# A change to a kernel

A Trainium2 kernel in raw Bass. Each change is traced through the code before it is run; then its result is given, and at the end why.

## The inputs

From the reference program:

~~~python
kernel_name = 'mk_gnn_resnorm_d4_gnn_r64_7ea764'
~~~

The reference program's inputs, by name, type and shape:

~~~text
x: float32 [50000, 96]
src: int32 [25000]
dst: int32 [25000]
edge_attr_17: float32 [25000, 17]
L0_gnn_W1: float32 [96, 17]
L0_gnn_b1: float32 [96]
L0_gnn_W2: float32 [96, 96]
L0_gnn_b2: float32 [96]
L0_gnn_Ws: float32 [96, 96]
L0_gnn_bs: float32 [96]
L0_gnn_Wn: float32 [96, 96]
L0_gnn_bn: float32 [96]
L3_gnn_W1: float32 [96, 96]
L3_gnn_b1: float32 [96]
L3_gnn_W2: float32 [96, 96]
L3_gnn_b2: float32 [96]
L3_gnn_prelu_a: float32 [96]
~~~

## The kernel

This version passes the check below. Parts that the changes do not touch are left out, as marked.

~~~python
from contextlib import ExitStack
import concourse.bass as bass
import numpy as np
from concourse import mybir
fp32 = mybir.dt.float32
bf16 = mybir.dt.bfloat16
i32 = mybir.dt.int32
ALU = mybir.AluOpType
ACT = mybir.ActivationFunctionType
AXX = mybir.AxisListType.X
N, E, D, ED = 50000, 25000, 96, 17
P = 128
U = 4
NT = -(-E // P)
GE = P * U
NGP = NT // U
NI = NGP
GF = E // GE
REST = E - GF * GE
CH = NT // 2
PAD = 65000.0
BIG = 1 << 20
TR = P * NT
LO = 256
HP = 98
NODES = HP * 2 * LO
MAGIC = 12582912.0
MF = 8
F_IN, F_OUT, F_SSTART, F_PD, F_L1 = range(5)
R_KEY, R_COL, R_CE, R_L1, R_CR, R_IC, R_OWN = range(7)
RG = 7
RO = 3
RA, RB, RW, RM = 2, 3, 2, 4
LAG = 12
HALF, FIRST = 25, 2
RECORDS_AT, SUMS_AHEAD = NGP, 3
# ... lines 37 to 42 stand in the diff
LOT_SENT = {"smooth": tuple((p, 0) for p in range(1, 16)) + ((15, 49),) * 2, "conv1": ((0, 49),) * 2}
LOT_LOADED = {"smooth": tuple((p, 42) for p in range(15)) + ((15, 12), (15, 24)), "conv1": ((0, 8), (0, 20))}
AHEAD = 60
EPS = 1e-5
GD = U * D
NP_ = 125
NJ = N // NP_
ZROWS = LO
K1, K2 = 10, 16
BETA = 0.9
THETA = BETA ** K1 + 0.1 * sum(BETA ** i for i in range(K1))
KAP = 1.0 + 0.1 / THETA
ROOTS = {
    "x1": (1.0, EPS),
    "x2": (1.0 + EPS / KAP ** 2, (EPS / KAP) ** 2),
    "x3": (1.0 + EPS * (KAP ** 2 + EPS) / (2 * KAP) ** 2, EPS ** 3 / (2 * KAP) ** 2),
    "twice": (1.0 + EPS / 4, EPS ** 2 / 4),
}
def slots_of(flat):
    return flat.rearrange("(g p u) -> p g u", p=P, u=U)
def by_group(x):
    return x.rearrange("p (g u) -> p g u", u=U)
def rows_of(table, g):
    return table[g * GE:(g + 1) * GE, :].rearrange("(p u) d -> p (u d)", u=U)
class Signal:
    def __init__(self, sem, first):
        self.sem, self.at = sem, first
class Chain:
    def __init__(self, eng, sem):
        self.eng, self.sem, self.n = eng, sem, 0
    def __call__(self, instruction):
        self.n += 1
        instruction.then_inc(self.sem, 1)
        self.eng.wait_ge(self.sem, self.n)
class Tail:
    def __init__(self, prog, s):
        nc = prog.nc
        self.p, self.nc = prog, nc
        nodes, slots = [("nodes", n) for n in range(NJ // U)], [("slots", n) for n in range(NGP)]
        self.jobs = nodes[:AHEAD] + slots + nodes[AHEAD:]
        self.count = len(self.jobs)
        def tmp(n, shape):
            return s.enter_context(nc.sbuf_tensor(f"tail_{n}", shape, fp32))
        self.X = tmp("x", [P, GD])
        self.xt = [tmp(f"xt{k}", [D, GE]) for k in range(2)]
        self.up, self.down = tmp("up", [D, GE]), tmp("down", [D, GE])
        self.Y = [tmp(f"y{k}", [P, GD]) for k in range(2)]
        self.H = tmp("h", [P, GD])
        self.stat, self.mv = tmp("stat", [P, U * 6]), tmp("mv", [P, U * 2])
        self.sc, self.of = ([tmp(f"{n}{k}", [P, U]) for k in range(2)] for n in ("sc", "of"))
        self.mean = tmp("mean", [P, U])
        names = ("landed", "lifted", "rect1", "rect2", "merged1", "merged2", "h1_kept", "h1_stored", "inner", "stats",
                 "rooted", "inverted", "normed")
        (self.landed, self.lifted, self.rect1, self.rect2, self.merged1, self.merged2, self.h1_kept, self.h1_stored,
         self.inner, self.stats, self.rooted, self.inverted, self.normed) = (prog.sem(f"tail_{n}") for n in names)
        self.stored = [prog.sem(f"tail_stored{k}") for k in range(2)]
# ... lines 99 to 151 left out
    def seen(self, eng, n, offset):
# ... lines 153 to 155 left out
        stepped = self.p.shared("pass_stepped")
# ... lines 157 to 161 left out
    def h1_before(self, n):
        return sum(self.slots(k) for k in range(n))
# ... lines 164 to 304 left out
class Program:
    def __init__(self, nc, ctx, ins, out):
        self.nc, self.ctx, self.i, self.out = nc, ctx, ins, out
        self.counters, self.fresh, self.locals = {}, [], []
        self.filled = [self.sem(f"group_filled{r}") for r in range(RG)]
        self.groups = 0
    def sem(self, name):
        return self.ctx.enter_context(self.nc.semaphore(name))
# ... lines 313 to 320 left out
    def shared(self, name, dma=False, pool_dma=False):
        if name not in self.counters:
            self.counters[name] = Signal(self.sem(name), 0 if pool_dma else 16 if dma else 1)
            if not pool_dma:
                self.fresh.append(self.counters[name])
        return self.counters[name]
# ... lines 327 to 330 left out
    def fills(self, q):
        return self.filled[(self.groups + q) % RG]
    def full(self, q):
        return 16 * U * ((self.groups + q) // RG + 1)
    def dram(self, name, shape, dt=fp32):
        return self.nc.dram_tensor(name, shape, dt).ap()
    def build(self):
# ... lines 338 to 395 left out
        self.lot_in, self.lot_out = ([self.sem(f"lot_{n}{k}") for k in range(2)] for n in ("in", "out"))
# ... lines 397 to 521 left out
    def count_edges(self):
# ... lines 523 to 526 left out
        with ExitStack() as s:
# ... lines 528 to 577 left out
            def _(pool):
# ... lines 579 to 601 left out
                for t in range(NT):
# ... lines 603 to 609 left out
                    if t % U == 0 and g >= RG:
                        pool.wait_ge(self.fills(g), self.full(g - RG))
# ... lines 612 to 614 left out
                    ).then_inc(self.fills(g), 16)
# ... lines 616 to 658 left out
            def _(dve):
# ... lines 660 to 719 left out
                def gate(n):
                    dve.wait_ge(G["product"], n + 1)
                    dve.wait_ge(self.fills(n), self.full(n))
# ... lines 723 to 918 left out
    def node_records(self):
        nc = self.nc
        with ExitStack() as s:
            def tmp(name, shape, dt=fp32):
                return s.enter_context(nc.sbuf_tensor(name, shape, dt))
            M = 2 * LO
            deg = [tmp(f"deg{k}", [HP, M]) for k in range(2)]
            cum, end, place, mask = (tmp(n, [HP, M]) for n in ("cum", "end", "place", "mask"))
# ... lines 927 to 950 left out
            def _(dve):
# ... lines 952 to 954 left out
                for k in range(2):
# ... lines 956 to 961 left out
                    link(nc.vector.tensor_scalar(end[:, :], cum[:, :], off[:, 0:1], -1.0, ALU.add, ALU.add))
                    link(nc.vector.tensor_single_scalar(mask[:, :], deg[k][:, :], 0.5, op=ALU.is_gt))
                    if k == 0:
                        link(nc.vector.scalar_tensor_tensor(out=place[:, :], in0=end[:, :], scalar=float(ZROWS),
# ... lines 966 to 968 left out
                    else:
                        link(nc.vector.tensor_mul(record[:, :, F_PD], end[:, :], mask[:, :]))
                    link(nc.vector.tensor_copy(record[:, :, (F_OUT, F_IN)[k]], deg[k][:, :]))
                    if k == 0:
                        link(nc.vector.scalar_tensor_tensor(out=record[:, :, F_SSTART], in0=end[:, :], scalar=1.0,
                                                            in1=deg[k][:, :], op0=ALU.add, op1=ALU.subtract))
                dve.sem_inc(made, 1)
            @block.sync
            def _(sp):
                sp.wait_ge(made, 1)
                sp.dma_start(self.meta.rearrange("(p m) f -> p (m f)", p=HP),
                             record[:, :, :].rearrange("p m f -> p (m f)")).then_inc(stored, 16)
                sp.wait_ge(stored, 16)
    def prepare(self):
        nc, i = self.nc, self.i
        T = self.T
        rows_in = self.XM[:, :].rearrange("p (t c) -> p t c", c=D + MF)
        with ExitStack() as s:
            def tmp(name, shape, dt=fp32):
                return s.enter_context(nc.sbuf_tensor(name, shape, dt))
            ms, md = tmp("meta_s", [P, NT, MF]), rows_in[:, :, D:D + MF]
            halves = slice(0, HALF * U), slice(HALF * U, NT)
            work = [[tmp(f"work{k}{n}", [P, h.stop - h.start])[:, :] for n in range(9)] for k, h in enumerate(halves)]
            record, row = tmp("edge_record", [P, NT, MF]), tmp("record_row", [P, NT], i32)
            blank = tmp("blank_record", [TR + U - E, MF])
            xt = [tmp(f"prep_xt{k}", [D + 2, GE]) for k in range(2)]
            at_ = [tmp(f"prep_at{k}", [D, GE]) for k in range(2)]
            MR = 3
            masks = [tmp(f"prep_mask{k}", [D, GE], bf16) for k in range(MR)]
            stat = tmp("prep_stat", [P, U * 6])
            mv = tmp("prep_mv", [P, U * 2])
            mean = [tmp(f"prep_mean{k}", [P, U]) for k in range(2)]
            sc, of = ([tmp(f"prep_{n}{k}", [P, 2 * U]) for k in range(2)] for n in ("scale", "shift"))
            S = {n: self.local(f"prep_{n}") for n in (
                "blanked", "made", "inner", "const", "roots", "rooted", "scanned", "stepped", "acopied", "aadded",
                "astats", "arooted", "ascaled", "anormed", "astored", "blank_stored", "joined")}
            masked = [self.local(f"prep_masked{k}") for k in range(MR)]
            cont = tmp("cont_s", [P, NT], bf16)
            none = tmp("none_s", [1, 1], bf16)
            seg = tmp("seg_c", [P, NT]), tmp("seg_e", [P, NT])
            got, after = ms, record
            key = got[:, :, R_KEY]
            got_in, linked = self.local("order_landed"), self.local("order_linked")
            def cols(x, g):
                return x[:, g * GD:(g + 1) * GD]
            def own(g):
                return rows_in[:, g * U:(g + 1) * U, 0:D]
            def by_row(x):
                return x.rearrange("p (u d) -> p u d", d=D)
            def scattered(eng):
                for q in range(3 * NGP - RG, 3 * NGP):
                    eng.wait_ge(self.fills(q), self.full(q))
            stage = s.enter_context(ExitStack())
            block = stage.enter_context(nc.Block())
            @block.gpsimd
            def _(pool):
                self.start(pool)
                for k, (index, of, into) in enumerate(((self.src_i, self.meta, ms), (self.dst_i, self.both_t, rows_in))):
                    if k:
# ... lines 1028 to 1035 stand in the diff
                                in_offset=bass.IndirectOffsetOnAxis(ap=index[:, t:t + 1], axis=0),
                            ).then_inc(self.fills(q), 16)
                pool.wait_ge(S["blank_stored"], 16)
                for g in range(NGP):
# ... lines 1040 to 1046 stand in the diff
                            out=self.rec[0:TR, :], out_offset=bass.IndirectOffsetOnAxis(ap=row[:, t:t + 1], axis=0),
                            in_=record[:, t, :], in_offset=None, bounds_check=TR - 1,
                            oob_is_err=False).then_inc(self.fills(q), 16)
                scattered(pool)
            @block.sync
            def _(sp):
                sp.wait_ge(S["blanked"], 1)
                sp.dma_start(self.rec[E:TR + U, :], blank[:, :]).then_inc(S["blank_stored"], 16)
                with nc.allow_non_contiguous_dma(reason="eight numbers of each row"):
                    sp.dma_start(self.both_t[:, D:D + MF], self.meta[0:N, :]).then_inc(S["joined"], 16)
                def load_mask(g):
                    if g >= MR:
                        sp.wait_ge(S["scanned"], g - MR + 1)
                    sp.dma_start(masks[g % MR][:, :], self.mask_d[g * GE:(g + 1) * GE].partition_broadcast(D)
                                 ).then_inc(masked[g % MR], 16)
                def order_in():
                    scattered(sp)
                    for to, k in ((got, 0), (after, 1)):
                        sp.dma_start(to[:, :, :].rearrange("p (g u) f -> p g (u f)", u=U),
                                     self.rec[k:k + TR, :].rearrange("(g p u) f -> p g (u f)", p=P, u=U)).then_inc(got_in, 16)
                def order_out():
                    sp.wait_ge(linked, 1)
                    with nc.allow_non_contiguous_dma(reason="four numbers of each partition"):
                        sp.dma_start(slots_of(self.mask_s[1:TR + 1]), by_group(cont[:, :])).then_inc(self.order_masked, 16)
                with nc.allow_non_contiguous_dma(reason="one number"):
                    sp.dma_start(self.mask_s[0:1].rearrange("(p u) -> p u", p=1), none[:, :]).then_inc(self.order_masked, 16)
                for g in range(NGP + 5):
                    if g < NGP:
                        load_mask(g)
                    if g == RECORDS_AT:
                        order_in()
                    if g == RECORDS_AT + 4:
                        order_out()
                    m = g - 5
                    if 0 <= m < NGP:
                        sp.wait_ge(S["anormed"], m + 1)
                        sp.dma_start(rows_of(self.x1t, m), cols(T, m)).then_inc(S["astored"], 16)
                        sp.dma_start(by_row(rows_of(self.tab2, m)), own(m)).then_inc(S["astored"], 16)
                sp.wait_ge(S["astored"], 32 * NGP)
            @block.tensor
            def _(pe):
                def turn_messages(g):
                    if g >= 2:
                        pe.wait_ge(S["scanned"], g - 1)
                    for u in range(U):
                        last = nc.tensor.transpose(self.bank[g % 2][0:D, u:GE:U], T[:, (g * U + u) * D:(g * U + u + 1) * D],
                                                   self.ident[:, :])
                    return last
                def turn_own(g):
                    q = NGP + g
                    pe.wait_ge(self.fills(q), self.full(q))
                    if g >= 2:
                        pe.wait_ge(S["acopied"], g - 1)
                    for u in range(U):
                        last = nc.tensor.transpose(self.bank[2 + g % 2][0:D, u * P:(u + 1) * P],
                                                   rows_in[:, g * U + u, 0:D], self.ident[:, :])
# ... lines 1103 to 1122 left out
            def _(act):
                a_ = nc.scalar
                def root(n, r, second, spread, done):
# ... lines 1126 to 1129 left out
                    a_.activation(sc[k][0:r, U:2 * U], var, ACT.Sqrt, bias=self.eps[second][0:r, :],
                                  scale=ROOTS[second][0]).then_inc(done, 1)
# ... lines 1132 to 1159 left out
            def _(dve):
# ... lines 1161 to 1186 left out
                def sums(g):
                    dve.wait_ge(S["stepped"], g + 3)
                    x = cols(T, g)
                    link(v.scalar_tensor_tensor(out=by_row(x), in0=by_row(self.bank[4 + g % 2][:, 0:GD]), scalar=0.0,
                                                in1=own(g), op0=ALU.max, op1=ALU.add))
# ... lines 1192 to 1208 left out
                for g in range(NGP + 3):
                    if g in (0, FIRST):
                        part = g // FIRST
                        landed = NGP + (NGP if part else HALF)
                        for q in range(landed - RG, landed):
                            dve.wait_ge(self.fills(q), self.full(q))
# ... lines 1215 to 1233 left out
            done, self.locals = self.locals, []
            @block.gpsimd
            def _(pool):
                for handle in done:
# ... lines 1238 to 1251 left out
        self.locals = done
# ... lines 1253 to 1265 left out
        dve.sem_inc(S["roots"], 1)
        link(v.memset(record[:, h, :], 0.0))
        link(v.tensor_single_scalar(fl, self.src_f[:, h], float(N), op=ALU.is_lt))
        link(v.tensor_add(rank, ms[:, h, F_SSTART], self.cnt[:, h]))
        link(v.scalar_tensor_tensor(out=rank, in0=rank, scalar=float(-BIG), in1=fl, op0=ALU.add, op1=ALU.mult))
        link(v.tensor_scalar(row[:, h], rank, float(BIG), None, ALU.add))
        link(v.tensor_single_scalar(fl, ms[:, h, F_IN], 0.5, op=ALU.is_gt))
        link(v.tensor_scalar(b, ms[:, h, F_L1], float(TR - ZROWS), None, ALU.add))
        link(v.tensor_copy(self.first_i[:, h], b))
        link(v.tensor_tensor(out=a, in0=ms[:, h, F_PD], in1=b, op=ALU.subtract))
        link(v.tensor_mul(a, a, fl))
        link(v.tensor_add(a, a, b))
        link(v.tensor_copy(self.l3[:, h], a))
        for k in range(2):
            link(v.scalar_tensor_tensor(out=b, in0=fl, scalar=float((2 + k) * TR), in1=a, op0=ALU.mult, op1=ALU.add))
            link(v.tensor_copy(self.l2[k][:, h], b))
        link(v.tensor_scalar(b, self.src_f[:, h], float(N - 1), float(TR), ALU.min, ALU.add))
        link(v.tensor_tensor(out=a, in0=ms[:, h, F_PD], in1=b, op=ALU.subtract))
        link(v.tensor_mul(a, a, fl))
        link(v.tensor_tensor(out=record[:, h, R_OWN], in0=a, in1=b, op=ALU.add))
        link(v.tensor_single_scalar(fl, md[:, h, F_OUT], 0.5, op=ALU.is_gt))
        link(v.tensor_scalar(a, md[:, h, F_L1], float(TR - ZROWS), None, ALU.add))
        link(v.tensor_tensor(out=a, in0=a, in1=md[:, h, F_PD], op=ALU.subtract))
        link(v.tensor_mul(a, a, fl))
        link(v.tensor_tensor(out=self.own2[:, h], in0=a, in1=md[:, h, F_PD], op=ALU.add))
        link(v.tensor_copy(record[:, h, R_KEY], self.src_f[:, h]))
        link(v.tensor_copy(record[:, h, R_COL], md[:, h, F_PD]))
        link(v.tensor_copy(record[:, h, R_L1], md[:, h, F_L1]))
        dve.wait_ge(S["rooted"], part + 1)
        link(v.reciprocal(self.dinv_e[:, h], ra))
        link(v.reciprocal(self.dinv_d[:, h], rb))
        link(v.tensor_single_scalar(self.root_d[:, h], rb, 1.0 / 9.0, op=ALU.mult))
        link(v.tensor_tensor(out=self.both[:, h], in0=self.dinv_d[:, h], in1=self.root_d[:, h], op=ALU.add))
        link(v.tensor_copy(record[:, h, R_IC], rc))
        link(v.reciprocal(re, re))
        link(v.tensor_single_scalar(record[:, h, R_CR], re, BETA, op=ALU.mult))
        link(v.reciprocal(rd, rd))
        link(v.tensor_copy(record[:, h, R_CE], rd))
    def passes(self, name, mode):
        nc, i = self.nc, self.i
        K = {"power": K1, "smooth": K2}.get(mode, 1)
        power, smooth, conv = mode == "power", mode == "smooth", mode in ("conv1", "conv2")
        out_rows = mode == "conv2"
        looped = not conv
        tables = {"power": self.tab1, "smooth": self.tab2}.get(mode)
        table_at = 2 * TR if smooth else ZROWS
        first = {"power": self.x1t[:, :], "smooth": self.tab2[0:2 * TR, :], "conv1": self.x3t, "conv2": self.h1t}[mode]
        index0 = {"power": self.col_i, "smooth": self.first_i}.get(mode, self.l3)
        later = self.l1 if power else self.l2
        segments = self.mask_s if power else self.mask_d
        before = {"power": self.col_c, "smooth": self.dinv_e}[mode] if looped else None
        names = ("scaled", "stepped", "scanned", "summed", "made", "ready", "kept", "inner", "stats", "rooted",
                 "inverted", "normed", "copied", "active")
        sig = {n: self.shared(f"pass_{n}") for n in names}
        (scaled, stepped, scanned, summed, made, ready, kept, inner, stats, rooted, inverted, normed, copied,
         active) = (sig[n] for n in names)
        stored = [self.shared(f"pass_stored{r}", True) for r in range(RO)]
        masked = [self.shared(f"pass_masked{r}", True) for r in range(RM)]
        ended = self.shared("pass_ended", True)
        sent = self.shared("pass_sent", pool_dma=True)
        T, XS = self.T, self.XS
        updates = (K - 1) * NGP
        own = NGP * smooth
        final = K - 1
        steps_of = NGP + (5 if conv else 1)
        late = 1 if conv else 0
        def back_at(g):
            return g + 2 if g + 2 < NGP else g + 1
        def backs(g):
            return [j for j in range(max(0, g - 2), min(g, NGP)) if back_at(j) == g]
        def updated(g):
            return [j for j in range(max(0, g - 3), min(g, NGP)) if back_at(j) + 1 == g]
        def step(eng, p, g):
            eng.wait_ge(stepped.sem, stepped.at + p * steps_of + g + 1)
        def step_back(eng, q):
            step(eng, q // NGP, back_at(q % NGP))
        def group(x, g):
            return x[:, g * GD:(g + 1) * GD]
        def a_bank(q):
            return self.bank[q % RA]
        def b_bank(q):
            return self.bank[RA + q % RB]
        def tile(b, t):
            return b[:, t % U * D:(t % U + 1) * D]
        def stores_before(r, n):
            return len(range(r, n, RO))
        with ExitStack() as s:
            def tmp(n, shape, dt=fp32):
                return s.enter_context(nc.sbuf_tensor(f"{name}_{n}", shape, dt))
            G = [tmp(f"g{r}", [P, GD]) for r in range(RG)]
            O = [tmp(f"o{r}", [P, GD]) for r in range(RO)]
            W = [tmp(f"w{r}", [D, GE]) for r in range(RW)]
            masks = [tmp(f"m{r}", [D, GE], bf16) for r in range(RM)]
            if smooth:
                split = self.sem("own_split")
            if power:
                own_landed = self.sem("own_landed")
            if conv:
                Z, zt, H = ([tmp(f"{n}{k}", sh) for k in range(2)] for n, sh in (("z", [P, GD]), ("zt", [D + 1, GE]),
                                                                               ("h", [P, GD])))
                zones, weight = self.sem(f"{name}_ones"), self.v1 if mode == "conv1" else self.v2
            if not conv or out_rows:
                stat, mv = tmp("stat", [P, U * 6]), [tmp(f"mv{k}", [P, U * 2]) for k in range(2)]
                s1, o1, s2, o2 = ([tmp(f"{n}{k}", [P, U]) for k in range(SR)] for n in ("s1", "o1", "s2", "o2"))
            tails = self.tails if looped else None
            lots_before = len(LOT_SENT["smooth"]) if conv else 0
            lots_sent, lots_loaded = LOT_SENT.get(mode, ()), LOT_LOADED.get(mode, ())
            block = s.enter_context(nc.Block())
            def background(kind, eng, p, g):
                if tails and 1 <= g <= SLOTS and p < final:
                    tails.turn(kind, eng, (p + (K1 - 1) * smooth) * SLOTS + g - 1)
            def landed(eng, q):
                eng.wait_ge(self.fills(own + q), self.full(own + q))
            def free(eng, q):
                if q >= RO:
                    r = q % RO
# ... lines 1382 to 1387 stand in the diff
                        in_=T[:, t * D:(t + 1) * D], in_offset=None, bounds_check=N - 1, oob_is_err=False,
                    ).then_inc(sent.sem, 16)
            def lot_groups(k):
                return sum(LOTS[:k]), sum(LOTS[:k + 1])
            def lots_out(k):
                return 16 * U * sum(LOTS[k % 2:k:2])
            def send_lots(pool, at):
                for n, when in enumerate(lots_sent):
                    if when == at:
                        send_lot(pool, lots_before + n)
            def send_lot(pool, k):
                a, b = lot_groups(k)
# ... lines 1400 to 1405 stand in the diff
                        bounds_check=N - 1, oob_is_err=False).then_inc(self.lot_out[k % 2], 16)
            @block.gpsimd
            def _(pool):
# ... lines 1409 to 1416 stand in the diff
                                in_offset=bass.IndirectOffsetOnAxis(ap=self.own2[:, t:t + 1], axis=0),
                            ).then_inc(self.fills(g), 16)
                for p in range(K):
                    index = later[(p + 1) % 2] if p else index0
# ... lines 1421 to 1426 stand in the diff
                                ).then_inc(own_landed, 16)
                        send_lots(pool, (p, 0))
                        for r in range(RO):
                            pool.wait_ge(stored[r].sem, stored[r].at + 16 * stores_before(r, p * NGP))
                    for g in range(NGP):
                        q = p * NGP + g
                        if q >= RG:
# ... lines 1434 to 1439 stand in the diff
                                in_=tables[0:table_at + (2 - p % 2) * TR, :] if p else first,
                                in_offset=bass.IndirectOffsetOnAxis(ap=index[:, t:t + 1], axis=0),
                            ).then_inc(self.fills(own + q), 16)
                        if out_rows and g >= LAG:
                            send(pool, g - LAG)
                send_lots(pool, (final, NGP))
                if out_rows:
                    for g in range(NGP - LAG, NGP):
                        send(pool, g)
                    pool.wait_ge(sent.sem, sent.at + 16 * NT)
                    for k in range(2):
                        pool.wait_ge(self.lot_out[k], 16 * U * sum(LOTS[k::2]))
            @block.tensor
            def _(pe):
                def turn(q):
                    if before is not None and q < NGP:
                        pe.wait_ge(scaled.sem, scaled.at + q + 1)
                    else:
                        landed(pe, q)
                    if q >= RA and not backs(q % NGP):
                        pe.wait_ge(scanned.sem, scanned.at + q - RA + 1)
                    for u in range(U):
                        last = nc.tensor.transpose(a_bank(q)[0:D, u:GE:U], G[q % RG][:, u * D:(u + 1) * D], self.ident[:, :])
                    return last
                def turn_back(q):
                    pe.wait_ge(scanned.sem, scanned.at + q + 1)
                    if q >= RB:
                        if power:
                            pe.wait_ge(made.sem, made.at + q - RB + 1)
                        else:
                            pe.wait_ge(summed.sem, summed.at + q - RB + 1)
                    for u in range(U):
                        last = nc.tensor.transpose(b_bank(q)[:, u * D:(u + 1) * D], W[q % RW][:, u:GE:U],
                                                   self.ident[0:D, 0:D])
                    return last
                def turn_sums(g):
                    pe.wait_ge(kept.sem, kept.at + g + 1)
                    if g:
                        pe.wait_ge(copied.sem, copied.at + g)
                    for u in range(U):
                        last = nc.tensor.transpose(self.bank[5][0:D, u * P:(u + 1) * P], Z[g % 2][:, u * D:(u + 1) * D],
                                                   self.ident[:, :])
                    return last
                def mult(g):
                    pe.wait_ge(copied.sem, copied.at + g + 1)
                    if g >= 2:
                        pe.wait_ge(active.sem, active.at + g - 1)
                    for u in range(U):
                        last = nc.tensor.matmul(self.bank[6 + g % 2][:, u * D:(u + 1) * D], zt[g % 2][:, u * P:(u + 1) * P],
                                                weight[:, :], start=True, stop=True)
                    return last
                if conv:
                    pe.wait_ge(zones, 2)
                for p in range(K):
                    for g in range(steps_of):
                        for n in backs(g):
                            last = turn_back(p * NGP + n)
                        if looped and g < NGP:
                            background("pe", pe, p, g)
                        if conv and 0 <= g - 4 < NGP:
                            last = turn_sums(g - 4)
                        if conv and 0 <= g - 5 < NGP:
                            last = mult(g - 5)
                        if g < NGP:
                            last = turn(p * NGP + g)
                        last.then_inc(stepped.sem, 1)
            @block.scalar
            def _(act):
                a = nc.scalar
                def prepare(g):
                    landed(act, g)
                    for t in range(g * U, (g + 1) * U):
                        last = a.activation(tile(G[g % RG], t), tile(G[g % RG], t), ACT.Copy, scale=before[:, t:t + 1])
                    last.then_inc(scaled.sem, 1)
                def weigh(g):
# ... lines 1515 to 1517 left out
                    for t in range(g * U, (g + 1) * U):
                        to, of = (tile(Z[g % 2], t),) * 2 if conv else (tile(group(T, g), t), tile(O[q % RO], t))
# ... lines 1520 to 1542 left out
                def normal(g):
                    act.wait_ge(inverted.sem, inverted.at + g + 1)
                    x, y = group(T, g), group(XS, g)
                    for u in range(U):
                        c = slice(u * D, (u + 1) * D)
                        if not out_rows:
# ... lines 1549 to 1553 left out
                for p in range(K):
                    for g in range(NGP + (1 if looped and p < final else 7 + late)):
# ... lines 1556 to 1561 left out
                        if (looped or out_rows) and 0 <= g - 5 - late < NGP:
                            root(g - 5 - late)
                        if (looped or out_rows) and 0 <= g - 7 - late < NGP:
# ... lines 1565 to 1573 left out
            def _(dve):
# ... lines 1575 to 1582 left out
                    dve.wait_ge(masked[q % RM].sem, masked[q % RM].at + 16 * (q // RM + 1))
                    if q % NGP:
                        dve.wait_ge(scanned.sem, scanned.at + q)
                    v.tensor_tensor_scan(out=W[q % RW][:, :], data0=masks[q % RM][:, :], data1=a_bank(q)[0:D, :],
                                         initial=W[(q - 1) % RW][:, GE - 1:GE] if q % NGP else 0.0, op0=ALU.mult,
                                         op1=ALU.add).then_inc(scanned.sem, 1)
                def sum_up(p, g):
                    q = p * NGP + g
                    if back_at(g) == NGP:
                        step_back(dve, q)
                    b = b_bank(q)[:, 0:GD]
                    if conv:
                        if g >= 2:
                            step(dve, 0, g + 2)
                        v.tensor_tensor(out=Z[g % 2][:, :], in0=b, in1=group(XS, g), op=ALU.add).then_inc(summed.sem, 1)
                        return
                    free(dve, q)
                    if p == 0:
                        dve.wait_ge(split, g + 1)
                    if RO <= q:
                        dve.wait_ge(ready.sem, ready.at + min(q - RO + 1, updates))
                    o = O[q % RO][:, :]
                    if p == final:
                        if g >= RO:
                            dve.wait_ge(kept.sem, kept.at + g - RO + 1)
                        link(v.scalar_tensor_tensor(out=o, in0=group(XS, g), scalar=10.0, in1=b, op0=ALU.mult, op1=ALU.add))
                        v.tensor_tensor(out=o, in0=o, in1=group(T, g), op=ALU.add).then_inc(summed.sem, 1)
                        return
                    v.tensor_tensor(out=o, in0=b, in1=group(T, g), op=ALU.add).then_inc(summed.sem, 1)
                def pass_on(p, g):
                    q = p * NGP + g
                    at = slice(g * U, (g + 1) * U)
                    o = O[q % RO][:, :].rearrange("p (u d) -> p u d", d=D)
                    if power:
                        if back_at(g) == NGP:
                            step_back(dve, q)
                        free(dve, q)
                        if q >= RO:
                            dve.wait_ge(ready.sem, ready.at + q - RO + 1)
                        of, by = b_bank(q)[:, 0:GD].rearrange("p (u d) -> p u d", d=D), self.lcoef if p == final else self.coef_s
                    else:
                        dve.wait_ge(summed.sem, summed.at + q + 1)
                        of, by = o, self.coef_d
                    v.tensor_tensor(out=o, in0=of, in1=by[:, at].unsqueeze(2).to_broadcast([P, U, D]), op=ALU.mult
                                    ).then_inc(made.sem, 1)
                def update(p, g):
                    q = p * NGP + g
                    there, o = group(T, g), O[q % RO][:, :]
                    dve.wait_ge(made.sem, made.at + q + 1)
                    if smooth:
                        v.tensor_tensor(out=there, in0=o, in1=group(XS, g), op=ALU.add).then_inc(ready.sem, 1)
                    elif p == 0:
                        v.tensor_copy(there, o).then_inc(ready.sem, 1)
                    else:
                        dve.wait_ge(ready.sem, ready.at + q - NGP + 1)
                        if p != final - 1:
                            v.tensor_tensor(out=there, in0=there, in1=o, op=ALU.add).then_inc(ready.sem, 1)
                            return
                        if g == 0:
                            dve.wait_ge(own_landed, 16 * NT)
                        by = self.icoef[:, g * U:(g + 1) * U].unsqueeze(2).to_broadcast([P, U, D])
                        cube = there.rearrange("p (u d) -> p u d", d=D)
                        link(v.tensor_tensor(out=there, in0=there, in1=o, op=ALU.add))
                        link(v.tensor_tensor(out=cube, in0=cube, in1=by, op=ALU.mult))
                        link(v.scalar_tensor_tensor(out=there, in0=group(XS, g), scalar=KAP, in1=there, op0=ALU.mult,
                                                    op1=ALU.add))
                        dve.sem_inc(ready.sem, 1)
                def spread(g):
                    x, mvg = group(T, g), mv[g % 2]
                    if g:
                        dve.wait_ge(stats.sem, stats.at + g)
                    if g >= 2:
                        dve.wait_ge(rooted.sem, rooted.at + g - 1)
                        dve.wait_ge(inverted.sem, inverted.at + g - 1)
                    for u in range(U):
                        last = v.bn_stats(out=stat[:, u * 6:(u + 1) * 6], in_=x[:, u * D:(u + 1) * D])
                    link(last)
                    for u in range(U):
                        last = v.bn_aggr(out=mvg[:, u * 2:(u + 1) * 2], in_=stat[:, u * 6:(u + 1) * 6])
                    last.then_inc(stats.sem, 1)
                def invert(g):
                    dve.wait_ge(rooted.sem, rooted.at + g + 1)
                    dve.wait_ge(stats.sem, stats.at + g + 1)
                    if g >= SR:
                        dve.wait_ge(normed.sem, normed.at + g - SR + 1)
                    k = g % SR
                    sc, of, sd, od = (x_[k][:, :] for x_ in (s1, o1, s2, o2))
                    mu = mv[g % 2][:, :].rearrange("p (u c) -> p u c", c=2)[:, :, 0]
                    def shift(to, by):
                        return v.scalar_tensor_tensor(out=to, in0=mu, scalar=-1.0, in1=by, op0=ALU.mult, op1=ALU.mult)
                    if power:
                        v.reciprocal(sd, sd)
                    link(v.reciprocal(sc, sc))
                    if smooth:
                        link(v.tensor_tensor(out=sd, in0=sc, in1=self.dinv_d[:, g * U:(g + 1) * U], op=ALU.mult))
                    last = shift(of, sc)
                    if not out_rows:
                        last = shift(od, sd)
                    last.then_inc(inverted.sem, 1)
                def activate(g):
                    step(dve, 0, g + 5)
                    if g >= 2 and not out_rows:
                        dve.wait_ge(normed.sem, normed.at + g - 1)
                    h = H[g % 2][:, :]
                    z = self.bank[6 + g % 2][:, 0:GD]
                    link(v.scalar_tensor_tensor(
                        out=h.rearrange("p (u d) -> p u d", d=D), in0=z.rearrange("p (u d) -> p u d", d=D),
                        scalar=0.0, in1=self.slope[:, :].unsqueeze(1).to_broadcast([P, U, D]), op0=ALU.min,
                        op1=ALU.mult))
                    link(v.scalar_tensor_tensor(out=h, in0=z, scalar=0.0, in1=h, op0=ALU.max, op1=ALU.add))
                    dve.sem_inc(active.sem, 1)
                    if out_rows:
                        x = group(T, g)
                        link(v.tensor_tensor(out=x, in0=x, in1=h, op=ALU.add))
                if conv:
                    for x in zt:
                        v.memset(x[D:D + 1, :], 1.0).then_inc(zones, 1)
                if smooth:
                    for g in range(NGP):
                        dve.wait_ge(self.fills(g), self.full(g))
# ... lines 1703 to 1708 left out
                for p in range(K):
# ... lines 1710 to 1723 left out
                    for g in range(NGP + 7 + late):
# ... lines 1725 to 1733 left out
                        if (looped or out_rows) and 0 <= g - 6 - late < NGP:
# ... lines 1735 to 1738 left out
                        if (looped or out_rows) and 0 <= g - 4 - late < NGP:
# ... lines 1740 to 1746 left out
            def _(sp):
# ... lines 1748 to 1754 left out
                def load_lot(k):
                    a, b = lot_groups(k)
                    if k >= 2:
                        sp.wait_ge(self.lot_out[k % 2], lots_out(k))
# ... lines 1759 to 1772 left out
                for p in range(K):
                    at = table_at + p % 2 * TR
                    for g in range(NGP + (1 if p < final else 8 + late)):
# ... lines 1776 to 1781 left out
                        if p < final:
                            for n in backs(g):
                                q = p * NGP + n
                                sp.wait_ge(made.sem, made.at + q + 1)
                                sp.dma_start(rows_of(tables[at:at + TR, :], n), O[q % RO][:, :]
                                             ).then_inc(stored[q % RO].sem, 16)
# ... lines 1788 to 1793 left out
                for r in range(RO):
                    if looped:
                        sp.wait_ge(stored[r].sem, stored[r].at + 16 * stores_before(r, updates))
        self.groups += own + K * NGP
# ... lines 1798 to 1805 left out
        for x in (stats, rooted, inverted):
            x.at += NGP * (looped or out_rows)
# ... lines 1808 to 1810 left out
        for r in range(RO):
# ... lines 1812 to 1839 left out
~~~

## The check

Each version is built for the chip and then run in the instruction-level simulator with its race detector on. The run must end, and the outputs must be finite and agree with the reference within bounds. A version can fail by a data race, a semaphore race, a deadlock, NaN or inf, wrong values, a read of memory that it has not written, or a refusal by the build. The simulator fills memory that was never written with NaN and refuses most reads of bytes that still belong to an earlier tile. The race detector takes semaphore waits and drains, with what follows from them, as order. Queue order serves between TensorE's matmuls and transposes, except in the row-tile case below; on another engine it does not order a compute instruction's write after an earlier compute instruction's read, whatever the distance. It also counts as data races, when nothing orders them, two engines on one PSUM bank and 32-partition quadrant, reads included; two matmuls from different row tiles of one tiling mode into one bank and quadrant; and two Pool instructions in which different Q7 cores both read or both write the same 16 partitions, the cores being counted from each operand's start partition. A wait on an engine's compute instruction covers its earlier compute instructions. Most reads of SBUF or PSUM bytes last written under another tensor's name are refused, padding included.

## Change 1, to the kernel above

~~~diff
--- before.py
+++ after.py
@@ -37,6 +37,7 @@
 PERIOD = 6
 SLOTS = 40
 OWN = 25
+AHEAD_GROUPS = 2
 SR = 3
 LOT_ROOM = (4, 3)
 LOTS = (2,) * 10 + (3,) * 5 + (3, 4, 3, 4)
@@ -1028,8 +1029,8 @@
                         pool.wait_ge(S["joined"], 16)
                     for g in range(NGP):
                         q = k * NGP + g
-                        if q >= RG:
-                            pool.wait_ge(self.fills(q), self.full(q - RG))
+                        if q >= AHEAD_GROUPS:
+                            pool.wait_ge(self.fills(q - AHEAD_GROUPS), self.full(q - AHEAD_GROUPS))
                         for t in range(g * U, (g + 1) * U):
                             nc.gpsimd.indirect_dma_start(
                                 out=into[:, t, :], out_offset=None, in_=of,
@@ -1040,7 +1041,7 @@
                     q = 2 * NGP + g
                     if g in (0, HALF):
                         pool.wait_ge(S["made"], 1 + g // HALF)
-                    pool.wait_ge(self.fills(q), self.full(q - RG))
+                    pool.wait_ge(self.fills(q - AHEAD_GROUPS), self.full(q - AHEAD_GROUPS))
                     pool.wait_ge(S["stepped"], min(g + SUMS_AHEAD, NGP))
                     for t in range(g * U, (g + 1) * U):
                         nc.gpsimd.indirect_dma_start(
@@ -1382,6 +1383,9 @@
                     eng.wait_ge(stored[r].sem, stored[r].at + 16 * stores_before(r, min(q, updates)))
             def send(pool, g):
                 pool.wait_ge(normed.sem, normed.at + g + 1)
+                back = 1 if g < NGP - LAG else AHEAD_GROUPS
+                if g >= back:
+                    pool.wait_ge(sent.sem, sent.at + 16 * U * (g - back + 1))
                 for t in range(g * U, (g + 1) * U):
                     nc.gpsimd.indirect_dma_start(
                         out=self.out, out_offset=bass.IndirectOffsetOnAxis(ap=self.tgt_d[:, t:t + 1], axis=0),
@@ -1400,6 +1404,9 @@
                 lot = self.lots[k % 2]
                 pool.wait_ge(self.lot_in[k % 2], 16 * (k // 2 + 1))
                 for t in range(a * U, b * U):
+                    done = t - a * U - AHEAD_GROUPS * U + 1
+                    if done > 0:
+                        pool.wait_ge(self.lot_out[k % 2], lots_out(k) + 16 * done)
                     nc.gpsimd.indirect_dma_start(
                         out=self.out, out_offset=bass.IndirectOffsetOnAxis(ap=self.tgt_s[:, t:t + 1], axis=0),
                         in_=lot[:, (t - a * U) * D:(t - a * U + 1) * D], in_offset=None,
@@ -1409,8 +1416,8 @@
                 self.start(pool)
                 if smooth:
                     for g in range(NGP):
-                        if g >= RG:
-                            pool.wait_ge(self.fills(g), self.full(g - RG))
+                        if g >= AHEAD_GROUPS:
+                            pool.wait_ge(self.fills(g - AHEAD_GROUPS), self.full(g - AHEAD_GROUPS))
                         for t in range(g * U, (g + 1) * U):
                             nc.gpsimd.indirect_dma_start(
                                 out=T[:, t * D:(t + 1) * D], out_offset=None, in_=first,
@@ -1421,6 +1428,8 @@
                     if p:
                         if power:
                             for t in range((p - 1) * OWN, min(p * OWN, NT)):
+                                if t >= AHEAD_GROUPS * U:
+                                    pool.wait_ge(own_landed, 16 * (t - AHEAD_GROUPS * U + 1))
                                 nc.gpsimd.indirect_dma_start(
                                     out=XS[:, t * D:(t + 1) * D], out_offset=None, in_=self.x1t,
                                     in_offset=bass.IndirectOffsetOnAxis(ap=self.own1[:, t:t + 1], axis=0),
@@ -1434,6 +1443,9 @@
                             step(pool, (q - RG) // NGP, (q - RG) % NGP)
                         elif smooth:
                             pool.wait_ge(self.fills(own + q), self.full(own + q - RG))
+                        back = 1 if out_rows and g > LAG else AHEAD_GROUPS
+                        if q >= back:
+                            pool.wait_ge(self.fills(own + q - back), self.full(own + q - back))
                         for t in range(g * U, (g + 1) * U):
                             nc.gpsimd.indirect_dma_start(
                                 out=tile(G[q % RG], t), out_offset=None,
~~~

### Trace

1. The hunks, in order.
 - Hunk 1 adds the constant `AHEAD_GROUPS = 2`.
 - Hunk 2 (`prepare`, gathers): Pool's wait moves from group q-RG to group q-2 on the `filled` semaphores.
 - Hunk 3 (`prepare`, scatter into `self.rec`): the same move for q = 98..146.
 - Hunk 4 (`send`): adds a Pool wait on `sent`.
 - Hunk 5 (`send_lot`): adds a Pool wait on `lot_out[k % 2]`, per DMA.
 - Hunk 6 (smooth's own rows into `T`): the same move as hunk 2.
 - Hunk 7 (power's own rows into `XS`): adds a Pool wait on `own_landed`, per DMA.
 - Hunk 8 (gathers into `G`): adds a Pool wait on the `filled` semaphore of group own+q-back.
 No tile, bank, shape or operand changes, so no space sum arises.

2. The constants. NT = ceil(25000/128) = 196, U = 4, NGP = 49, RG = 7, LAG = 12. `fills(q)` selects semaphore `(groups + q) % 7`, and `full(q)` is 64 * ((groups + q)//7 + 1). Each group is four DMAs of 16, hence 64.

3. Hunk 2: does dropping the q-7 wait let two groups be in flight on one semaphore? q = 0 and 1 do not wait. q = 2 waits for group 0, q = 3 for group 1, and q = 7 for group 5. Group 7 shares group 0's semaphore, and group 0 was awaited at q = 2. For a middle trip, q = 60 waits for 58, and 53 was awaited at q = 55. When `full(q-2)` is awaited, only group q-2 and fully completed predecessors have been issued on that semaphore: q+5 comes later on Pool. The value is therefore the sum of every increment issued there, and no other mixture can meet it. q = 97 waits for 95. This hunk closes.

4. Hunk 3. q = 98 waits for 96, so the chain continues unbroken from the gathers. Group 98's semaphore was last used by 91, awaited at q = 93. The last trip, q = 146, waits for 144. `scattered(pool)` then awaits the last seven groups, 140..146. The `S["made"]`, `S["blank_stored"]` and `S["stepped"]` waits remain. The new wait depends only on DMAs already issued by Pool, so it adds no cycle.

5. Hunk 6. In smooth, g = 2 waits for group 0 and g = 48 waits for 46. Groups 47 and 48 are not awaited here. The main loop starts at own+0 = 49; its retained `elif smooth` wait names own+q-RG = 42, already complete. q = 5 names 47 and q = 6 names 48, which are the previous users of those two semaphores. No group overlaps another on one semaphore.

6. Hunk 8. With back = 2, q = 2 waits for own+0, again a value that is the total issued on that semaphore. In conv2, back = 1 from g = 13, where the wait names group 12. The retained `step(pool, ...)` still guards reuse of the `G` slot. Could the wait deadlock against `send`? Pool issued the awaited gather before the wait, and that gather needs no later Pool instruction. It closes.

7. Hunk 7: is a wait at 16 * (t-7) on `own_landed` met by one set of increments only? The code is:
 `if t >= AHEAD_GROUPS * U: pool.wait_ge(own_landed, 16 * (t - AHEAD_GROUPS * U + 1))`
 followed by a DMA that does `.then_inc(own_landed, 16)`. In pass p = 1 of power, t runs 0..24. The DMAs of t = 0..7 are issued with no wait on `own_landed` between them. At t = 8 the wait is `own_landed >= 16`. Eight DMAs are outstanding, able to bring the semaphore to 128. The value 16 can come from t = 0 alone, from t = 5 alone, or from single engine increments of several DMAs. At t = 9 the threshold is 32 with nine issued. At t = 24 it is 272 = 16 * 17 with 24 issued, leaving seven DMAs beyond the threshold. In p = 2, t = 25 waits for 288 with 25 issued.

8. Does Pool's queue order make that wait unique? The Trainium skill, on DMA bandwidth and descriptors, says that a software-generated DMA posts one increment from each of 16 engines, that these finish independently, and that two DMAs in flight sharing a semaphore can satisfy the earlier one's threshold before it has landed. It also says that nothing orders DMAs across the 16 engines. Issue order on Pool therefore does not identify which DMA met the value 16. No other printed wait separates t = 0..7: between those DMAs stands only the loop.

9. Is a race on this wait harmless, since `XS` columns are distinct per t and the data consumer waits for `16 * NT`? The data is safe: `dve.wait_ge(own_landed, 16 * NT)` demands all 196 DMAs, 3136, and so is unique. A semaphore race, though, concerns the wait itself, and the check fails a wait that different increments can meet. The intermediate waits are of that kind. The passing code had only the 3136 wait printed on this semaphore.

10. Is there a sign that the discipline matters in this kernel? Smooth's own rows also go to distinct columns `T[:, t * D:(t + 1) * D]`, yet the earlier code rotated seven semaphores and waited for `full(g - RG)` before reusing one. No slot of memory needed that. It keeps one group at a time on a semaphore. This agrees with step 8 but is not by itself a proof; unlike those waits, the new `own_landed` waits stop in the middle of an outstanding set.

11. Hunk 5. For a lot of two groups, t - a*U runs 0..7 and `done` is -7..0, so nothing is added. For a lot of three groups, offset 8 gives done = 1: wait `lots_out(k) + 16` with eight DMAs of lot k in flight. Offset 11 waits for +64 with eleven issued. Lots of four groups go to offset 15, done = 8. The base is sound, because SP loads lot k >= 2 only after `lot_out[k % 2]` reaches `lots_out(k)`, and Pool waits for `lot_in`. Above the base the thresholds are partial again. This is a second fault of the same kind, first in lot 10, which is sent in smooth.

12. Hunk 4. For g < 37, back = 1: send g waits for 64 * g, all that was issued, which is unique. g = 37 waits for 64 * 36 = 2304, already reached at send 36. g = 38 waits for 64 * 37 = 2368 with groups 36 and 37 possibly both in flight, 128 above 2304. Mixtures of their increments meet it, up to g = 48, which waits for 64 * 47. This is a third instance, in conv2. The final `16 * NT` wait stays unique.

13. Could the new partial waits hang instead? Each threshold is below what has already been issued: 16 against 128 at t = 8, 2368 against 2432 at g = 38. They are always reached.

14. Weighing. The rotated `filled` waits are all totals and close. The data accesses keep their old guards, so wrong values or a data race have no source in the printed lines. The earliest fault is the `own_landed >= 16` wait in power's p = 1, independent of schedule as a matter of structure; the three-group lots and the conv2 tail follow. The residual doubt is whether the detector takes DMAs of one Pool queue as completing in order, which would make all three unique. The forecast is a semaphore race on `own_landed`.

Verdict before the run: it fails with a semaphore race (chance of passing: 27 in 100).

### Result

The version failed with a semaphore race.

~~~text
SemaphoreRace: Pool (I-21737) waits for semaphore $237 own_landed >= 16, which can be met by Pool (I-21713) (incremented it to 16) and also by Pool (I-21734) (incremented it to 128): on hardware the wait may pass after either.
~~~

## Trying a fix

Steps 7 and 8 found it: `own_landed >= 16` is t = 8's wait, 128 the total of t = 0..7. Every throttle wait must name all increments issued, so waiting once per eight DMAs serves; steps 11 and 12's waits on `lot_out` and `sent` are mended likewise.

~~~diff
--- before.py
+++ after.py
@@ -1384,7 +1384,6 @@
             def send(pool, g):
                 pool.wait_ge(normed.sem, normed.at + g + 1)
-                back = 1 if g < NGP - LAG else AHEAD_GROUPS
-                if g >= back:
-                    pool.wait_ge(sent.sem, sent.at + 16 * U * (g - back + 1))
+                if g and (g < NGP - LAG or g % AHEAD_GROUPS == 0):
+                    pool.wait_ge(sent.sem, sent.at + 16 * U * g)
                 for t in range(g * U, (g + 1) * U):
                     nc.gpsimd.indirect_dma_start(
@@ -1405,6 +1404,6 @@
                 pool.wait_ge(self.lot_in[k % 2], 16 * (k // 2 + 1))
                 for t in range(a * U, b * U):
-                    done = t - a * U - AHEAD_GROUPS * U + 1
-                    if done > 0:
+                    done = t - a * U
+                    if done and done % (AHEAD_GROUPS * U) == 0:
                         pool.wait_ge(self.lot_out[k % 2], lots_out(k) + 16 * done)
                     nc.gpsimd.indirect_dma_start(
@@ -1429,6 +1428,6 @@
                         if power:
                             for t in range((p - 1) * OWN, min(p * OWN, NT)):
-                                if t >= AHEAD_GROUPS * U:
-                                    pool.wait_ge(own_landed, 16 * (t - AHEAD_GROUPS * U + 1))
+                                if t and t % (AHEAD_GROUPS * U) == 0:
+                                    pool.wait_ge(own_landed, 16 * t)
                                 nc.gpsimd.indirect_dma_start(
                                     out=XS[:, t * D:(t + 1) * D], out_offset=None, in_=self.x1t,
~~~

Each wait now equals the total issued: 128 at t = 8, `lots_out(k) + 128` at offset 8 of a lot, 64 * 38 at send 38. Later increments are issued after the wait, and the bound of eight DMAs per stream stays. Every threshold is reachable, so no deadlock follows, and no space is added. The remaining risk is a fault in the `filled` waits or left-out lines that the first message hid. Chance of passing: 88 in 100.

The patched version passed the check.

The pass confirms that the three waits, mended together, close the race; no hunk ran alone, and nothing was run on a chip. "Every throttle wait must name all increments issued" is too strong: send 37's 2304 lay below 2368 issued, yet send 36 had already secured it. The patch cures the fault and keeps the bound of eight DMAs on each semaphore that it touches, but the waits that it mends give up the sliding window: at t = 8 Pool waits for all eight `own_landed` DMAs.

## Why change 1 failed

An increment that a wait does not count is safe when it is ordered after the wait, or after the increments that the wait counts. At t = 8 the wait counts one DMA's increments, and those of the other seven DMAs already issued are ordered after neither. Before the change the printed lines held no partial wait on `own_landed`.

On a chip the early pass is real, but no data hang on it: DVE first waits for all rows. For the results only the checker objects.

The trace in hindsight. The forecast was right: steps 7 and 8 decided it. Recounted, 272 at t = 24 leaves seven of 24 beyond it, and 2368 stands against 2432 at g = 38. The result settles step 14's doubt whether one Pool queue counts as completing in order: it does not. The faults of steps 11 and 12 were never reported alone; the patched version has neither, since the lot waits now name `lots_out(k) + 128` at offset 8 and send 38 waits for 64 * 38.

To carry over. When a change adds a throttle wait on a DMA semaphore, compare each threshold with everything already issued on that semaphore. A threshold below that total is safe if the increments beyond it are ordered after those that it counts, for example by an earlier wait, or if an earlier wait of the same engine has already secured it. Otherwise, and if no drain has secured it either, it has to be mended, even if no data depend on it, for example with rotated semaphores that hold one group at a time, as the `filled` waits have, or with a wait for the whole total.
